# A change to a kernel

A Trainium2 kernel in raw Bass. Each change is traced through the code before it is run; then its result is given, and at the end why.

## The kernel

This version passes the check below.

~~~python
from contextlib import ExitStack
import concourse.bass as bass
from concourse import mybir
ALU = mybir.AluOpType
ACT = mybir.ActivationFunctionType
AXIS = mybir.AxisListType
F32 = mybir.dt.float32
F32R = mybir.dt.float32r
P = 128
def attention_then_channel_filter(nc, x, theta_wT, phi_wT, g_wT, o_w, gamma, taps, out, ring):
    B, C, HW = x.shape
    K = theta_wT.shape[1]
    CG = g_wT.shape[1]
    SIDE = 32
    M = HW // 4
    TAPS = taps.shape[1]
    CT = C // P
    MT = M // P
    HALF = HW // 2
    NT = HALF // P
    MH = M // 2
    R_SHIFT = 3 * K
    SHIFT_ROWS = 2 * 2 * NT
    K_AUG = R_SHIFT + SHIFT_ROWS
    REACH = TAPS // 2
    K_EDGE = 3 * 2 * REACH
    EDGE_LOADS = 3 * 2 * 16
    assert HW == SIDE * SIDE and C == 2 * P and CG == P and K == 32 and HALF == 512
    PAIRS = B // 2
    x_v = x.rearrange("b (t p) n -> b p t n", p=P)
    out_v = out.rearrange("b (t p) n -> b p t n", p=P)
    with ExitStack() as ctx:
        def sb(name, shape, dt=F32):
            return ctx.enter_context(nc.sbuf_tensor(name, shape, dt))
        def sem(name):
            return ctx.enter_context(nc.semaphore(name))
        tp_raw = sb("tp_raw", [P, CT, 2, K])
        g_raw = sb("g_raw", [P, CT, P])
        tp_w = sb("tp_w", [P, CT, 4, K], F32R)
        g_hi_w = sb("g_hi_w", [P, CT, CG], F32R)
        g_lo_w = sb("g_lo_w", [P, CT, CG], F32R)
        o_sb = sb("o_sb", [P, CT, CG])
        gamma_sb = sb("gamma_sb", [P, 1])
        taps_sb = sb("taps_sb", [1, TAPS])
        ring_sb = sb("ring_sb", [1, 2 * C])
        band_rev = sb("band_rev", [P, CT, C])
        band = sb("band", [P, CT, C])
        band_hi = sb("band_hi", [P, CT, C], F32R)
        band_lo = sb("band_lo", [P, CT, C], F32R)
        edge_w = sb("edge_w", [K_EDGE, CT * P], F32R)
        w2 = sb("w2", [P, C])
        w2_hi = sb("w2_hi", [P, C], F32R)
        w2_lo = sb("w2_lo", [P, C], F32R)
        ident = sb("ident", [P, P])
        ident_r = sb("ident_r", [P, P], F32R)
        own_tile = sb("own_tile", [SHIFT_ROWS, 2 * NT, P])
        x_raw = sb("x_raw", [P, 2, CT, HW])
        x_hi = sb("x_hi", [P, 2, CT, HW], F32R)
        x_lo = sb("x_lo", [P, 2, CT, HW], F32R)
        x_edge = sb("x_edge", [K_EDGE, 2, CT, HW], F32R)
        theta_aug = sb("theta_aug", [P, 2, HW], F32R)
        phi_aug = sb("phi_aug", [P, 2, M], F32R)
        thetaphi = sb("thetaphi", [2 * K, 2, HALF])
        thetaphi_rest = sb("thetaphi_rest", [2 * K, 2, HALF])
        phi_pool = sb("phi_pool", [K, M])
        g_pool = sb("g_pool", [P, M])
        g_hi = sb("g_hi", [P, M], F32R)
        g_lo = sb("g_lo", [P, M], F32R)
        value_hi = sb("value_hi", [P, 2, MT, C], F32R)
        value_lo = sb("value_lo", [P, 2, MT, C], F32R)
        neg_max = sb("neg_max", [P, 2 * NT])
        exp_sum = sb("exp_sum", [P, 2 * NT])
        shift_parts = sb("shift_parts", [P, 2 * NT, 2], F32R)
        prob = sb("prob", [P, 2, MT, HALF])
        prob_hi = sb("prob_hi", [P, 2, MT, HALF], F32R)
        prob_lo = sb("prob_lo", [P, 2, MT, HALF], F32R)
        y = sb("y", [P, 2, CT, HW])
        psX = ctx.enter_context(nc.psum_tensor("psX", [P, 2, HALF], F32))
        psZ = ctx.enter_context(nc.psum_tensor("psZ", [P, 2, HALF], F32))
        psY = ctx.enter_context(nc.psum_tensor("psY", [P, 2, HALF], F32))
        psV = ctx.enter_context(nc.psum_tensor("psV", [P, 2, HALF], F32))
        scores_ps = [psX, psZ]
        thetaphi_ps = [psY[:, 0, :], psY[:, 1, :]]
        g_ps = [psV[:, 0, :], psY[:, 0, :]]
        value_ps = psV[:, 1, :]
        out_ps = [[psV[:, 1, :], psV[:, 0, :]], [psY[:, 1, :], psV[:, 0, :]]]
        last_out_ps = [out_ps[0], [psY[:, 1, :], psY[:, 0, :]]]
        w2_ps = psV[:, 1, 0:C]
        shift_ps = psZ[0:SHIFT_ROWS, 0, 0:P]
        ln_sum_ps = psZ[:, 1, 0:2 * NT]
        shift_sum_ps = psZ[:, 1, 2 * NT:4 * NT]
        proj_w_loaded = sem("proj_w_loaded")
        g_w_loaded = sem("g_w_loaded")
        g_w_hi_ready = sem("g_w_hi_ready")
        g_w_ready = sem("g_w_ready")
        o_loaded = sem("o_loaded")
        taps_loaded = sem("taps_loaded")
        ring_zeroed = sem("ring_zeroed")
        ring_filled = sem("ring_filled")
        ring_ready = sem("ring_ready")
        ring_stored = sem("ring_stored")
        band_loaded = sem("band_loaded")
        band_ready = sem("band_ready")
        proj_w_hi_ready = sem("proj_w_hi_ready")
        proj_w_ready = sem("proj_w_ready")
        band_parts_ready = sem("band_parts_ready")
        edge_w_loaded = sem("edge_w_loaded")
        w2_done = sem("w2_done")
        w2_scaled = sem("w2_scaled")
        w2_hi_ready = sem("w2_hi_ready")
        w2_ready = sem("w2_ready")
        ident_zeroed = sem("ident_zeroed")
        ident_ready = sem("ident_ready")
        ident_r_ready = sem("ident_r_ready")
        own_tile_ready = sem("own_tile_ready")
        phi_ones_ready = sem("phi_ones_ready")
        x0_loaded = [sem("x0_loaded0"), sem("x0_loaded1")]
        x_loaded = [sem("x_loaded0"), sem("x_loaded1")]
        x_hi_ready = [sem("x_hi_ready0"), sem("x_hi_ready1")]
        x_lo_ready = [sem("x_lo_ready0"), sem("x_lo_ready1")]
        x_edge_loaded = [sem("x_edge_loaded0"), sem("x_edge_loaded1")]
        thetaphi_done = sem("thetaphi_done")
        thetaphi_rest_ready = sem("thetaphi_rest_ready")
        thetaphi_summed = sem("thetaphi_summed")
        theta_hi_ready = sem("theta_hi_ready")
        theta_lo_ready = sem("theta_lo_ready")
        phi_pooled = sem("phi_pooled")
        phi_hi_ready = sem("phi_hi_ready")
        phi_ready = sem("phi_ready")
        g_done = sem("g_done")
        g_pooled = sem("g_pooled")
        g_hi_ready = sem("g_hi_ready")
        g_lo_ready = sem("g_lo_ready")
        value_done = sem("value_done")
        value_hi_ready = sem("value_hi_ready")
        value_lo_ready = sem("value_lo_ready")
        scores_done = sem("scores_done")
        neg_max_ready = sem("neg_max_ready")
        exp_sum_ready = sem("exp_sum_ready")
        ln_sum_ready = sem("ln_sum_ready")
        shift_ready = sem("shift_ready")
        shift_hi_ready = sem("shift_hi_ready")
        shift_parts_ready = sem("shift_parts_ready")
        shift_rows_done = sem("shift_rows_done")
        shift_rows_ready = sem("shift_rows_ready")
        scoresT_done = sem("scoresT_done")
        prob_ready = sem("prob_ready")
        prob_hi_ready = sem("prob_hi_ready")
        prob_lo_ready = sem("prob_lo_ready")
        x_used = sem("x_used")
        out_done = sem("out_done")
        out_evacuated = [[sem(f"out_evacuated{h}{f}") for f in range(CT)] for h in range(2)]
        y_stored = [sem("y_stored0"), sem("y_stored1")]
        block = ctx.enter_context(nc.Block())
        def upto(per_image, i, par, within):
            return i * (2 * per_image) + (par * per_image + within)
        def following(i, par):
            return (i, 1) if par == 0 else (i + 1, 0)
        def over_images(engine, image):
            image(0, 0)
            image(0, 1)
            with engine.Fori(1, PAIRS - 1) as i:
                image(i, 0)
                image(i, 1)
            image(PAIRS - 1, 0)
            image(PAIRS - 1, 1)
        def is_number(i):
            return isinstance(i, int)
        def has_next(i, par):
            return not (is_number(i) and i == PAIRS - 1 and par == 1)
        def has_next_but_one(i, par):
            return not (is_number(i) and i == PAIRS - 1)
        def is_last(i, par):
            return not has_next(i, par)
        def is_first(i, par):
            return is_number(i) and i == 0 and par == 0
        @block.sync
        def _(sp):
            def load(i, par):
                sp.dma_start(x_raw[:, par], x_v[2 * i + par]).then_inc(x_loaded[par], 16)
            sp.dma_start(x_raw[:, 0, :, 0:HALF], x_v[0][:, :, 0:HALF]).then_inc(x0_loaded[0], 16)
            sp.dma_start(tp_raw[:, :, 0, :], theta_wT.rearrange("(t p) k -> p t k", p=P)).then_inc(proj_w_loaded, 16)
            sp.dma_start(tp_raw[:, :, 1, :], phi_wT.rearrange("(t p) k -> p t k", p=P)).then_inc(proj_w_loaded, 16)
            sp.dma_start(x_raw[:, 0, :, HALF:HW], x_v[0][:, :, HALF:HW]).then_inc(x0_loaded[1], 16)
            sp.dma_start(g_raw[:], g_wT.rearrange("(t p) k -> p t k", p=P)).then_inc(g_w_loaded, 16)
            sp.wait_ge(ring_ready, 1)
            sp.dma_start(ring, ring_sb[0:1, :]).then_inc(ring_stored, 16)
            sp.wait_ge(ring_stored, 16)
            for t in range(CT):
                diagonals = bass.AP(tensor=ring.tensor, offset=t * P, ap=[[1, P], [1, C]])
                sp.dma_start(band_rev[:, t, :], diagonals).then_inc(band_loaded, 16)
            load(0, 1)
            def stack_edges(dst, loaded, parts):
                for n, part in enumerate(parts):
                    for e, rows in enumerate((slice(0, REACH), slice(P - REACH, P))):
                        row = (2 * n + e) * REACH
                        sp.dma_start(dst[row:row + REACH].bitcast(F32), part[rows].bitcast(F32)).then_inc(loaded, 16)
            def x_edges(i, par):
                for h in range(2):
                    sp.wait_ge(x_lo_ready[h], upto(1, i, par, 1))
                stack_edges(x_edge[:, par], x_edge_loaded[par], (x_hi[:, par], x_lo[:, par], x_hi[:, par]))
            x_edges(0, 0)
            sp.wait_ge(band_parts_ready, 2)
            hi, lo = (b[:, :, :].rearrange("p t c -> p (t c)")[:, P:P + CT * P] for b in (band_hi, band_lo))
            stack_edges(edge_w[:, :], edge_w_loaded, (hi, hi, lo))
            def image(i, par):
                if has_next(i, par):
                    x_edges(*following(i, par))
                if has_next_but_one(i, par):
                    for h in range(2):
                        sp.wait_ge(x_lo_ready[h], upto(1, i, par, 1))
                    load(i + 1, par)
                if has_next(i, par):
                    sp.wait_ge(out_evacuated[1][1], upto(1, i, par, 1))
                    sp.dma_start(out_v[2 * i + par], y[:, par]).then_inc(y_stored[par], 16)
                else:
                    for h in range(2):
                        for f in range(CT):
                            cols = slice(h * HALF, (h + 1) * HALF)
                            sp.wait_ge(out_evacuated[h][f], upto(1, i, par, 1))
                            sp.dma_start(out_v[2 * i + par][:, f, cols], y[:, par, f, cols]).then_inc(y_stored[par], 16)
            over_images(sp, image)
            sp.wait_ge(y_stored[0], 16 * PAIRS)
            sp.wait_ge(y_stored[1], 16 * (PAIRS - 1 + 4))
        @block.gpsimd
        def _(pool):
            pool.dma_start(o_sb[:], o_w.rearrange("(t p) k -> p t k", p=P)).then_inc(o_loaded, 16)
            pool.dma_start(gamma_sb[:], gamma.partition_broadcast(P)).then_inc(o_loaded, 16)
            nc.gpsimd.memset(ident[:], 0.0).then_inc(ident_zeroed, 1)
            pool.wait_ge(ident_zeroed, 1)
            nc.gpsimd.affine_select(out=ident[:], in_=ident[:], compare_op=ALU.not_equal, fill=1.0, base=0,
                                    pattern=[[-1, P]], channel_multiplier=1).then_inc(ident_ready, 1)
            nc.gpsimd.memset(own_tile[:], 1.0).then_inc(own_tile_ready, 1)
            pool.wait_ge(own_tile_ready, 1)
            nc.gpsimd.affine_select(out=own_tile[:], in_=own_tile[:], compare_op=ALU.is_ge, fill=0.0, base=0,
                                    pattern=[[-2, 2 * NT], [0, P]], channel_multiplier=1).then_inc(own_tile_ready, 1)
            pool.wait_ge(own_tile_ready, 2)
            nc.gpsimd.affine_select(out=own_tile[:], in_=own_tile[:], compare_op=ALU.is_ge, fill=0.0, base=1,
                                    pattern=[[2, 2 * NT], [0, P]], channel_multiplier=-1).then_inc(own_tile_ready, 1)
            pool.wait_ge(band_loaded, CT * 16)
            nc.gpsimd.tensor_copy(band[:], band_rev[:, :, ::-1]).then_inc(band_ready, 1)
            pool.wait_ge(band_ready, 1)
            nc.gpsimd.tensor_copy(band_hi[:], band[:]).then_inc(band_parts_ready, 1)
            pool.wait_ge(band_parts_ready, 1)
            nc.gpsimd.tensor_tensor(band_lo[:], band[:], band_hi[:].bitcast(F32), ALU.subtract).then_inc(band_parts_ready, 1)
            def x_low_of_half_0(i, par):
                cols = slice(0, HALF)
                pool.wait_ge(x_hi_ready[0], upto(1, i, par, 1))
                nc.gpsimd.tensor_tensor(x_lo[:, par, :, cols], x_raw[:, par, :, cols],
                                        x_hi[:, par, :, cols].bitcast(F32), ALU.subtract).then_inc(x_lo_ready[0], 1)
            def prob_low(i, par, h):
                pool.wait_ge(prob_hi_ready, upto(2, i, par, h + 1))
                nc.gpsimd.tensor_tensor(prob_lo[:, h], prob[:, h], prob_hi[:, h].bitcast(F32),
                                        ALU.subtract).then_inc(prob_lo_ready, 1)
            x_low_of_half_0(0, 1)
            pool.wait_ge(w2_scaled, 1)
            pool.wait_ge(w2_hi_ready, 1)
            nc.gpsimd.tensor_tensor(w2_lo[:], w2[:], w2_hi[:].bitcast(F32), ALU.subtract).then_inc(w2_ready, 1)
            def image(i, par):
                if has_next(i, par):
                    for h in range(2):
                        prob_low(i, par, h)
                if has_next_but_one(i, par):
                    x_low_of_half_0(i + 1, par)
            over_images(pool, image)
        @block.scalar
        def _(act):
            nc.scalar.preload_act_table_set("natural_log_exp_and_others")
            act.dma_start(taps_sb[:], taps).then_inc(taps_loaded, 16)
            def x_high(i, par, h):
                cols = slice(h * HALF, (h + 1) * HALF)
                act.wait_ge(x_loaded[par], 16 * (i + par))
                if not is_number(i) or i > 0:
                    act.wait_ge(x_used, upto(2, i, par, h - 3))
                nc.scalar.copy(x_hi[:, par, :, cols], x_raw[:, par, :, cols]).then_inc(x_hi_ready[h], 1)
            def take_thetaphi_rest(i, par, h):
                act.wait_ge(thetaphi_done, upto(2, i, par, h + 1))
                nc.scalar.copy(thetaphi_rest[:, h, :], thetaphi_ps[h][2 * K:4 * K, :]).then_inc(thetaphi_rest_ready, 1)
            def theta_high(i, par, h):
                act.wait_ge(thetaphi_summed, upto(2, i, par, h + 1))
                for rows in (slice(0, K), slice(K, 2 * K)):
                    nc.scalar.copy(theta_aug[rows, par, h * HALF:(h + 1) * HALF],
                                   thetaphi[0:K, h, :]).then_inc(theta_hi_ready, 1)
            def exp_sums(i, par, h):
                act.wait_ge(neg_max_ready, upto(2, i, par, h + 1))
                tiles = scores_ps[h][:, :, :].rearrange("p a (b m) -> p (a b) m", m=M)
                for t in range(NT):
                    col = h * NT + t
                    last = nc.scalar.activation(tiles[:, t, :], tiles[:, t, :], ACT.Exp,
                                                bias=neg_max[:, col:col + 1], accum_out=exp_sum[:, col:col + 1])
                last.then_inc(exp_sum_ready, 1)
            def ln_sums(i, par):
                act.wait_ge(exp_sum_ready, upto(2, i, par, 2))
                nc.scalar.activation(ln_sum_ps, exp_sum[:], ACT.Ln).then_inc(ln_sum_ready, 1)
            def probabilities(i, par, h):
                act.wait_ge(scoresT_done, upto(2, i, par, h + 1))
                nc.scalar.activation(prob[:, h], scores_ps[h][:, :, :], ACT.Exp).then_inc(prob_ready, 1)
            def probabilities_high(i, par, h):
                nc.scalar.activation(prob_hi[:, h], scores_ps[h][:, :, :], ACT.Exp).then_inc(prob_hi_ready, 1)
            def value_high(i, par):
                act.wait_ge(value_done, upto(1, i, par, 1))
                nc.scalar.copy(value_hi[:, par], value_ps.rearrange("p (t c) -> p t c", t=MT)).then_inc(value_hi_ready, 1)
            def out_of_psum(i, par, h, f):
                act.wait_ge(out_done, upto(4, i, par, 2 * h + f + 1))
                if (h, f) == (0, 0) and not (is_number(i) and i == 0):
                    act.wait_ge(y_stored[par], 16 * i)
                bank = (last_out_ps if is_last(i, par) else out_ps)[h][f]
                nc.scalar.copy(y[:, par, f, h * HALF:(h + 1) * HALF], bank).then_inc(out_evacuated[h][f], 1)
            act.wait_ge(x0_loaded[1], 16)
            nc.scalar.copy(x_hi[:, 0, :, HALF:HW], x_raw[:, 0, :, HALF:HW]).then_inc(x_hi_ready[1], 1)
            for h in range(2):
                take_thetaphi_rest(0, 0, h)
            for h in range(2):
                theta_high(0, 0, h)
            for h in range(2):
                x_high(0, 1, h)
            act.wait_ge(w2_done, 1)
            act.wait_ge(o_loaded, 2 * 16)
            nc.scalar.activation(w2[:], w2_ps, ACT.Identity, scale=gamma_sb[:, 0:1]).then_inc(w2_scaled, 1)
            nc.scalar.activation(w2_hi[:], w2_ps, ACT.Identity, scale=gamma_sb[:, 0:1]).then_inc(w2_hi_ready, 1)
            for h in range(2):
                exp_sums(0, 0, h)
            ln_sums(0, 0)
            for h in range(2):
                take_thetaphi_rest(0, 1, h)
            value_high(0, 0)
            theta_high(0, 1, 0)
            def image(i, par):
                ni, npar = following(i, par)
                ahead = has_next(i, par)
                probabilities(i, par, 0)
                if ahead and not is_first(i, par):
                    take_thetaphi_rest(ni, npar, 0)
                probabilities_high(i, par, 0)
                if ahead and not is_first(i, par):
                    take_thetaphi_rest(ni, npar, 1)
                    theta_high(ni, npar, 0)
                if ahead:
                    theta_high(ni, npar, 1)
                probabilities(i, par, 1)
                probabilities_high(i, par, 1)
                if ahead:
                    exp_sums(ni, npar, 0)
                out_of_psum(i, par, 0, 0)
                if ahead:
                    exp_sums(ni, npar, 1)
                    ln_sums(ni, npar)
                out_of_psum(i, par, 1, 0)
                if ahead:
                    value_high(ni, npar)
                if has_next_but_one(i, par):
                    x_high(i + 1, par, 1)
                out_of_psum(i, par, 1, 1)
            over_images(act, image)
        @block.vector
        def _(dve):
            nc.vector.memset(ring_sb[:], 0.0).then_inc(ring_zeroed, 1)
            nc.vector.memset(phi_aug[R_SHIFT:P, :, :].bitcast(F32), 1.0).then_inc(phi_ones_ready, 1)
            dve.wait_ge(taps_loaded, 16)
            dve.wait_ge(ring_zeroed, 1)
            mid = C - 1 - REACH
            nc.vector.tensor_copy(ring_sb[0:1, 0:REACH], taps_sb[0:1, TAPS - REACH:]).then_inc(ring_filled, 1)
            nc.vector.tensor_copy(ring_sb[0:1, mid + C:2 * C - 1], taps_sb[0:1, 0:REACH]).then_inc(ring_filled, 1)
            nc.vector.tensor_copy(ring_sb[0:1, mid:mid + TAPS], taps_sb[0:1, :]).then_inc(ring_filled, 1)
            dve.wait_ge(ring_filled, 3)
            nc.vector.tensor_scalar_add(ring_sb[0:1, C - 1:C], ring_sb[0:1, C - 1:C], 1.0).then_inc(ring_ready, 1)
            dve.wait_ge(proj_w_loaded, 2 * 16)
            nc.vector.tensor_copy(tp_w[:, :, 0:2], tp_raw[:]).then_inc(proj_w_hi_ready, 1)
            dve.wait_ge(proj_w_hi_ready, 1)
            nc.vector.tensor_tensor(tp_w[:, :, 2:4], tp_raw[:], tp_w[:, :, 0:2].bitcast(F32),
                                    ALU.subtract).then_inc(proj_w_ready, 1)
            def x_high(i, par, h):
                cols = slice(h * HALF, (h + 1) * HALF)
                dve.wait_ge(x_loaded[par], 16 * (i + par))
                if not is_number(i) or i > 0:
                    dve.wait_ge(x_used, upto(2, i, par, h - 3))
                nc.vector.tensor_copy(x_hi[:, par, :, cols], x_raw[:, par, :, cols]).then_inc(x_hi_ready[h], 1)
            def x_low_of_half_1(i, par):
                cols = slice(HALF, HW)
                dve.wait_ge(x_hi_ready[1], upto(1, i, par, 1))
                nc.vector.tensor_tensor(x_lo[:, par, :, cols], x_raw[:, par, :, cols], x_hi[:, par, :, cols].bitcast(F32),
                                        ALU.subtract).then_inc(x_lo_ready[1], 1)
            def pool2(dst, src):
                return nc.vector.tensor_reduce(dst.rearrange("p (r c) -> p r c", c=SIDE // 2),
                                               src.rearrange("p (r a c b) -> p r c a b", a=2, b=2, c=SIDE // 2),
                                               AXIS.XY, ALU.max)
            def sum_thetaphi(i, par, h):
                dve.wait_ge(thetaphi_rest_ready, upto(2, i, par, h + 1))
                nc.vector.tensor_tensor(thetaphi[:, h, :], thetaphi_ps[h][0:2 * K, :], thetaphi_rest[:, h, :],
                                        ALU.add).then_inc(thetaphi_summed, 1)
            def theta_low(i, par, h):
                cols = slice(h * HALF, (h + 1) * HALF)
                dve.wait_ge(theta_hi_ready, upto(4, i, par, 2 * h + 2))
                nc.vector.tensor_tensor(theta_aug[2 * K:3 * K, par, cols], thetaphi[0:K, h, :],
                                        theta_aug[0:K, par, cols].bitcast(F32), ALU.subtract).then_inc(theta_lo_ready, 1)
            def pool_phi(i, par, h):
                dve.wait_ge(thetaphi_summed, upto(2, i, par, h + 1))
                pool2(phi_pool[:, h * MH:(h + 1) * MH], thetaphi[K:2 * K, h, :]).then_inc(phi_pooled, 1)
            def split_phi(i, par):
                dve.wait_ge(phi_pooled, upto(2, i, par, 2))
                for rows in (slice(0, K), slice(2 * K, 3 * K)):
                    nc.vector.tensor_copy(phi_aug[rows, par, :], phi_pool[:]).then_inc(phi_hi_ready, 1)
                dve.wait_ge(phi_hi_ready, upto(2, i, par, 2))
                nc.vector.tensor_tensor(phi_aug[K:2 * K, par, :], phi_pool[:], phi_aug[0:K, par, :].bitcast(F32),
                                        ALU.subtract).then_inc(phi_ready, 1)
            def pool_g(i, par, h):
                dve.wait_ge(g_done, upto(2, i, par, h + 1))
                pool2(g_pool[:, h * MH:(h + 1) * MH], g_ps[h]).then_inc(g_pooled, 1)
            def split_g(i, par):
                dve.wait_ge(g_pooled, upto(2, i, par, 2))
                nc.vector.tensor_copy(g_hi[:], g_pool[:]).then_inc(g_hi_ready, 1)
                dve.wait_ge(g_hi_ready, upto(1, i, par, 1))
                nc.vector.tensor_tensor(g_lo[:], g_pool[:], g_hi[:].bitcast(F32), ALU.subtract).then_inc(g_lo_ready, 1)
            def value_low(i, par):
                dve.wait_ge(value_hi_ready, upto(1, i, par, 1))
                nc.vector.tensor_tensor(value_lo[:, par], value_ps.rearrange("p (t c) -> p t c", t=MT),
                                        value_hi[:, par].bitcast(F32), ALU.subtract).then_inc(value_lo_ready, 1)
            def out_of_psum(i, par):
                dve.wait_ge(out_done, upto(4, i, par, 2))
                if not (is_number(i) and i == 0):
                    dve.wait_ge(y_stored[par], 16 * i)
                nc.vector.tensor_copy(y[:, par, 1, 0:HALF], out_ps[0][1]).then_inc(out_evacuated[0][1], 1)
            def prob_low(i, par, h):
                dve.wait_ge(prob_hi_ready, upto(2, i, par, h + 1))
                nc.vector.tensor_tensor(prob_lo[:, h], prob[:, h], prob_hi[:, h].bitcast(F32),
                                        ALU.subtract).then_inc(prob_lo_ready, 1)
            def maxima(i, par, h):
                dve.wait_ge(scores_done, upto(2, i, par, h + 1))
                tiles = scores_ps[h][:, :, :].rearrange("p a (b m) -> p (a b) m", m=M)
                nc.vector.tensor_reduce(neg_max[:, h * NT:(h + 1) * NT], tiles, AXIS.X, ALU.max,
                                        negate=True).then_inc(neg_max_ready, 1)
            def shifts(i, par):
                dve.wait_ge(ln_sum_ready, upto(1, i, par, 1))
                nc.vector.tensor_tensor(shift_sum_ps, neg_max[:], ln_sum_ps, ALU.subtract).then_inc(shift_ready, 1)
                dve.wait_ge(shift_ready, upto(1, i, par, 1))
                nc.vector.tensor_copy(shift_parts[:, :, 0], shift_sum_ps).then_inc(shift_hi_ready, 1)
                dve.wait_ge(shift_hi_ready, upto(1, i, par, 1))
                nc.vector.tensor_tensor(shift_parts[:, :, 1], shift_sum_ps, shift_parts[:, :, 0].bitcast(F32),
                                        ALU.subtract).then_inc(shift_parts_ready, 1)
            def shift_rows(i, par, h):
                dve.wait_ge(shift_rows_done, upto(1, i, par, 1))
                row = shift_ps[:, :].rearrange("q (o n) -> q o n", o=1).broadcast_to([SHIFT_ROWS, NT, P])
                rows = theta_aug[R_SHIFT:K_AUG, par, :].rearrange("q (t n) -> q t n", n=P)
                tiles = slice(h * NT, (h + 1) * NT)
                nc.vector.tensor_tensor(rows[:, tiles, :], row, own_tile[:, tiles, :],
                                        ALU.mult).then_inc(shift_rows_ready, 1)
            dve.wait_ge(ident_ready, 1)
            nc.vector.tensor_copy(ident_r[:], ident[:]).then_inc(ident_r_ready, 1)
            dve.wait_ge(x0_loaded[0], 16)
            nc.vector.tensor_copy(x_hi[:, 0, :, 0:HALF], x_raw[:, 0, :, 0:HALF]).then_inc(x_hi_ready[0], 1)
            for h in range(2):
                cols = slice(h * HALF, (h + 1) * HALF)
                dve.wait_ge(x_hi_ready[h], 1)
                nc.vector.tensor_tensor(x_lo[:, 0, :, cols], x_raw[:, 0, :, cols], x_hi[:, 0, :, cols].bitcast(F32),
                                        ALU.subtract).then_inc(x_lo_ready[h], 1)
            dve.wait_ge(g_w_loaded, 16)
            nc.vector.tensor_copy(g_hi_w[:], g_raw[:]).then_inc(g_w_hi_ready, 1)
            dve.wait_ge(g_w_hi_ready, 1)
            nc.vector.tensor_tensor(g_lo_w[:], g_raw[:], g_hi_w[:].bitcast(F32), ALU.subtract).then_inc(g_w_ready, 1)
            for h in range(2):
                sum_thetaphi(0, 0, h)
                pool_phi(0, 0, h)
            theta_low(0, 0, 0)
            split_phi(0, 0)
            theta_low(0, 0, 1)
            maxima(0, 0, 0)
            pool_g(0, 0, 0)
            maxima(0, 0, 1)
            pool_g(0, 0, 1)
            x_low_of_half_1(0, 1)
            split_g(0, 0)
            shifts(0, 0)
            sum_thetaphi(0, 1, 0)
            dve.wait_ge(own_tile_ready, 3)
            for h in range(2):
                shift_rows(0, 0, h)
            value_low(0, 0)
            def image(i, par):
                ni, npar = following(i, par)
                if not has_next(i, par):
                    for h in range(2):
                        prob_low(i, par, h)
                    out_of_psum(i, par)
                    return
                if not is_first(i, par):
                    sum_thetaphi(ni, npar, 0)
                pool_phi(ni, npar, 0)
                sum_thetaphi(ni, npar, 1)
                pool_phi(ni, npar, 1)
                theta_low(ni, npar, 0)
                split_phi(ni, npar)
                theta_low(ni, npar, 1)
                pool_g(ni, npar, 0)
                for h in range(2):
                    maxima(ni, npar, h)
                pool_g(ni, npar, 1)
                split_g(ni, npar)
                if has_next_but_one(i, par):
                    x_high(i + 1, par, 0)
                out_of_psum(i, par)
                shifts(ni, npar)
                for h in range(2):
                    shift_rows(ni, npar, h)
                if has_next_but_one(i, par):
                    x_low_of_half_1(i + 1, par)
                value_low(ni, npar)
            over_images(dve, image)
        @block.tensor
        def _(pe):
            def three(dst, w_parts, v_parts, first, last):
                (wh, wl), (vh, vl) = w_parts, v_parts
                nc.tensor.matmul(dst, wh, vh, start=first, stop=False)
                nc.tensor.matmul(dst, wh, vl, start=False, stop=False)
                return nc.tensor.matmul(dst, wl, vh, start=False, stop=last)
            def x_parts(par, t, h):
                cols = slice(h * HALF, (h + 1) * HALF)
                return x_hi[:, par, t, cols], x_lo[:, par, t, cols]
            def theta_phi(i, par, h):
                if h == 0 and not is_first(i, par):
                    pe.wait_ge(g_pooled, upto(2, i, par, 0))
                elif h == 1 and (not is_number(i) or i > 0):
                    pe.wait_ge(out_evacuated[1][0], upto(1, i, par, -1))
                elif h == 1 and par == 1:
                    pe.wait_ge(thetaphi_summed, 2)
                cols = slice(h * HALF, (h + 1) * HALF)
                for part, ready in ((x_hi, x_hi_ready), (x_lo, x_lo_ready)):
                    pe.wait_ge(ready[h], upto(1, i, par, 1))
                    for t in range(CT):
                        last = nc.tensor.matmul(thetaphi_ps[h], tp_w[:, t].rearrange("p a k -> p (a k)"),
                                                part[:, par, t, cols], start=part is x_hi and t == 0,
                                                stop=part is x_lo and t == CT - 1)
                last.then_inc(thetaphi_done, 1)
            def g_projection(i, par, h):
                if h == 0 and (not is_number(i) or i > 0):
                    pe.wait_ge(out_evacuated[1][1], upto(1, i, par, -1))
                elif h == 0 and par == 1:
                    pe.wait_ge(g_pooled, 1)
                if h == 1:
                    pe.wait_ge(thetaphi_summed, upto(2, i, par, 1))
                pe.wait_ge(x_lo_ready[h], upto(1, i, par, 1))
                for t in range(CT):
                    last = three(g_ps[h], (g_hi_w[:, t, :], g_lo_w[:, t, :]), x_parts(par, t, h), t == 0, t == CT - 1)
                last.then_inc(g_done, 1)
            def values(i, par):
                if is_first(i, par):
                    pe.wait_ge(w2_ready, 1)
                else:
                    pe.wait_ge(out_evacuated[0][0], upto(1, i, par, 0))
                pe.wait_ge(g_lo_ready, upto(1, i, par, 1))
                for t in range(MT):
                    tile = slice(t * P, (t + 1) * P)
                    last = three(value_ps[:, t * C:(t + 1) * C], (g_hi[:, tile], g_lo[:, tile]),
                                 (w2_hi[:], w2_lo[:]), True, True)
                last.then_inc(value_done, 1)
            def scores(i, par, h):
                pe.wait_ge(theta_lo_ready, upto(2, i, par, h + 1))
                pe.wait_ge(phi_ready, upto(1, i, par, 1))
                if not is_first(i, par):
                    pe.wait_ge(prob_hi_ready, upto(2, i, par, h - 1))
                tiles = scores_ps[h][:, :, :].rearrange("p a (b m) -> p (a b) m", m=M)
                for t in range(NT):
                    n0 = h * HALF + t * P
                    last = nc.tensor.matmul(tiles[:, t, :], theta_aug[0:R_SHIFT, par, n0:n0 + P],
                                            phi_aug[0:R_SHIFT, par, :], start=True, stop=True)
                last.then_inc(scores_done, 1)
            def shifts_to_rows(i, par):
                pe.wait_ge(shift_parts_ready, upto(1, i, par, 1))
                nc.tensor.matmul(shift_ps, shift_parts[:, :, :].rearrange("p t s -> p (t s)"), ident_r[:],
                                 start=True, stop=True).then_inc(shift_rows_done, 1)
            def scores_transposed(i, par, h):
                pe.wait_ge(shift_rows_ready, upto(2, i, par, h + 1))
                for t in range(MT):
                    last = nc.tensor.matmul(scores_ps[h][:, t, :], phi_aug[0:K_AUG, par, t * P:(t + 1) * P],
                                            theta_aug[0:K_AUG, par, h * HALF:(h + 1) * HALF], start=True, stop=True)
                last.then_inc(scoresT_done, 1)
            def bank(i, par, h, f):
                return (last_out_ps if is_last(i, par) else out_ps)[h][f]
            def filter_x(i, par, h, f):
                if is_first(i, par) and (h, f) == (0, 0):
                    pe.wait_ge(band_parts_ready, 2)
                    pe.wait_ge(edge_w_loaded, EDGE_LOADS)
                if (h, f) == (0, 0):
                    pe.wait_ge(value_lo_ready, upto(1, i, par, 1))
                elif (h, f) == (0, 1):
                    if has_next(i, par):
                        pe.wait_ge(g_pooled, upto(2, *following(i, par), 1))
                    else:
                        pe.wait_ge(out_evacuated[1][1], upto(1, i, par, 0))
                elif (h, f) == (1, 0):
                    if has_next(i, par):
                        pe.wait_ge(thetaphi_summed, upto(2, *following(i, par), 2))
                    else:
                        pe.wait_ge(out_evacuated[1][0], upto(1, i, par, 0))
                elif has_next(i, par):
                    pe.wait_ge(out_evacuated[0][1], upto(1, i, par, 1))
                cols = slice(f * P, (f + 1) * P)
                three(bank(i, par, h, f), (band_hi[:, f, cols], band_lo[:, f, cols]), x_parts(par, f, h), True, False)
                if (h, f) == ((1, 0) if is_last(i, par) else (0, 0)):
                    pe.wait_ge(x_edge_loaded[par], EDGE_LOADS * (i + 1))
                other = 1 - f
                last = nc.tensor.matmul(bank(i, par, h, f), edge_w[:, other * P:(other + 1) * P],
                                        x_edge[:, par, other, h * HALF:(h + 1) * HALF], start=False, stop=False)
                if f == CT - 1:
                    last.then_inc(x_used, 1)
            def add_attention(i, par, h, f, tiles=range(MT)):
                pe.wait_ge(prob_lo_ready, upto(2, i, par, h + 1))
                cols = slice(f * P, (f + 1) * P)
                for t in tiles:
                    last = three(bank(i, par, h, f), (value_hi[:, par, t, cols], value_lo[:, par, t, cols]),
                                 (prob_hi[:, h, t, :], prob_lo[:, h, t, :]), False, t == MT - 1)
                if t == MT - 1:
                    last.then_inc(out_done, 1)
            pe.wait_ge(proj_w_ready, 1)
            for h in range(2):
                theta_phi(0, 0, h)
            pe.wait_ge(g_w_ready, 1)
            g_projection(0, 0, 0)
            pe.wait_ge(o_loaded, 2 * 16)
            pe.wait_ge(band_ready, 1)
            for t in range(CT):
                last = nc.tensor.matmul(w2_ps, o_sb[:, t, :], band[:, t, :], start=t == 0, stop=t == CT - 1)
            last.then_inc(w2_done, 1)
            pe.wait_ge(phi_ones_ready, 1)
            for h in range(2):
                scores(0, 0, h)
            g_projection(0, 0, 1)
            g_projection(0, 1, 0)
            for h in range(2):
                theta_phi(0, 1, h)
            values(0, 0)
            pe.wait_ge(ident_r_ready, 1)
            shifts_to_rows(0, 0)
            def image(i, par):
                ni, npar = following(i, par)
                if is_last(i, par):
                    scores_transposed(i, par, 0)
                    filter_x(i, par, 1, 0)
                    scores_transposed(i, par, 1)
                    filter_x(i, par, 0, 0)
                    filter_x(i, par, 0, 1)
                    filter_x(i, par, 1, 1)
                    for f in range(CT):
                        add_attention(i, par, 0, f)
                    for f in range(CT):
                        add_attention(i, par, 1, f)
                    return
                scores_transposed(i, par, 0)
                if not is_first(i, par):
                    theta_phi(ni, npar, 0)
                scores_transposed(i, par, 1)
                if not is_first(i, par):
                    theta_phi(ni, npar, 1)
                    g_projection(ni, npar, 0)
                filter_x(i, par, 0, 0)
                g_projection(ni, npar, 1)
                filter_x(i, par, 1, 0)
                scores(ni, npar, 0)
                add_attention(i, par, 0, 0, range(0, 1))
                scores(ni, npar, 1)
                add_attention(i, par, 0, 0, range(1, MT))
                filter_x(i, par, 0, 1)
                add_attention(i, par, 0, 1)
                add_attention(i, par, 1, 0)
                values(ni, npar)
                filter_x(i, par, 1, 1)
                shifts_to_rows(ni, npar)
                add_attention(i, par, 1, 1)
            over_images(pe, image)
def kernel(x, L0_conv_theta_w, L0_conv_phi_w, L0_conv_g_w, L0_conv_o_w, L0_conv_gamma, L1_conv_inhibition_filter):
    import numpy as np
    import concourse.bacc as bacc
    from concourse.bass_utils import run_bass_kernel_spmd
    x = np.asarray(x)
    B, C, H, W = x.shape
    arrays = {
        "x": np.ascontiguousarray(x).reshape(B, C, H * W),
        "theta_wT": np.ascontiguousarray(np.asarray(L0_conv_theta_w).T),
        "phi_wT": np.ascontiguousarray(np.asarray(L0_conv_phi_w).T),
        "g_wT": np.ascontiguousarray(np.asarray(L0_conv_g_w).T),
        "o_w": np.ascontiguousarray(np.asarray(L0_conv_o_w)),
        "gamma": np.asarray(L0_conv_gamma).reshape(1),
        "taps": np.asarray(L1_conv_inhibition_filter).reshape(1, -1),
    }
    nc = bacc.Bacc("TRN2", target_bir_lowering=False, num_devices=1)
    aps = [nc.dram_tensor(name, a.shape, mybir.dt.from_np(a.dtype), kind="ExternalInput").ap()
           for name, a in arrays.items()]
    out = nc.dram_tensor("out", (B, C, H * W), F32, kind="ExternalOutput").ap()
    ring = nc.dram_tensor("ring", (1, 2 * C), F32, kind="Internal").ap()
    attention_then_channel_filter(nc, *aps, out, ring)
    got = run_bass_kernel_spmd(nc, [arrays], core_ids=[0])
    return got.results[0]["out"].reshape(B, C, H, W)
~~~

## The check

Each version is built for the chip and then run in the instruction-level simulator with its race detector on. The run must end, and the outputs must be finite and agree with the reference within bounds. A version can fail by a data race, a semaphore race, a deadlock, NaN or inf, wrong values, a read of memory that it has not written, or a refusal by the build. The simulator fills memory that was never written with NaN and refuses most reads of bytes that still belong to an earlier tile. The race detector takes semaphore waits and drains, with what follows from them, as order. Queue order serves between TensorE's matmuls and transposes, except in the row-tile case below; on another engine it does not order a compute instruction's write after an earlier compute instruction's read, whatever the distance. It also counts as data races, when nothing orders them, two engines on one PSUM bank and 32-partition quadrant, reads included; two matmuls from different row tiles of one tiling mode into one bank and quadrant; and two Pool instructions in which different Q7 cores both read or both write the same 16 partitions, the cores being counted from each operand's start partition. A wait on an engine's compute instruction covers its earlier compute instructions. Most reads of SBUF or PSUM bytes last written under another tensor's name are refused, padding included.

## Change 1, to the kernel above

~~~diff
--- before.py
+++ after.py
@@ -149,6 +149,9 @@
         prob_lo_ready = sem("prob_lo_ready")
         x_used = sem("x_used")
         out_done = sem("out_done")
+        last_part_done = sem("last_part_done")
+        last_part_evacuated = [sem("last_part_evacuated0"), sem("last_part_evacuated1")]
+        last_part_stored = [sem("last_part_stored0"), sem("last_part_stored1")]
         out_evacuated = [[sem(f"out_evacuated{h}{f}") for f in range(CT)] for h in range(2)]
         y_stored = [sem("y_stored0"), sem("y_stored1")]
         block = ctx.enter_context(nc.Block())
@@ -172,6 +175,8 @@
             return not (is_number(i) and i == PAIRS - 1)
         def is_last(i, par):
             return not has_next(i, par)
+        def last_part(part):
+            return slice(HALF + part * M, HALF + (part + 1) * M)
         def is_first(i, par):
             return is_number(i) and i == 0 and par == 0
         @block.sync
@@ -214,14 +219,18 @@
                     sp.wait_ge(out_evacuated[1][1], upto(1, i, par, 1))
                     sp.dma_start(out_v[2 * i + par], y[:, par]).then_inc(y_stored[par], 16)
                 else:
-                    for h in range(2):
-                        for f in range(CT):
-                            cols = slice(h * HALF, (h + 1) * HALF)
-                            sp.wait_ge(out_evacuated[h][f], upto(1, i, par, 1))
-                            sp.dma_start(out_v[2 * i + par][:, f, cols], y[:, par, f, cols]).then_inc(y_stored[par], 16)
+                    for h, f in ((0, 0), (0, 1), (1, 0)):
+                        cols = slice(h * HALF, (h + 1) * HALF)
+                        sp.wait_ge(out_evacuated[h][f], upto(1, i, par, 1))
+                        sp.dma_start(out_v[2 * i + par][:, f, cols], y[:, par, f, cols]).then_inc(y_stored[par], 16)
+                    sp.wait_ge(last_part_evacuated[0], 1)
+                    cols = last_part(0)
+                    sp.dma_start(out_v[2 * i + par][:, 1, cols], y[:, par, 1, cols]).then_inc(last_part_stored[0], 16)
             over_images(sp, image)
             sp.wait_ge(y_stored[0], 16 * PAIRS)
-            sp.wait_ge(y_stored[1], 16 * (PAIRS - 1 + 4))
+            sp.wait_ge(y_stored[1], 16 * (PAIRS - 1 + 3))
+            for part in range(2):
+                sp.wait_ge(last_part_stored[part], 16)
         @block.gpsimd
         def _(pool):
             pool.dma_start(o_sb[:], o_w.rearrange("(t p) k -> p t k", p=P)).then_inc(o_loaded, 16)
@@ -350,7 +359,13 @@
                     value_high(ni, npar)
                 if has_next_but_one(i, par):
                     x_high(i + 1, par, 1)
-                out_of_psum(i, par, 1, 1)
+                if ahead:
+                    out_of_psum(i, par, 1, 1)
+                else:
+                    act.wait_ge(last_part_done, 2)
+                    nc.scalar.copy(y[:, par, 1, last_part(1)], last_out_ps[1][1][:, M:2 * M]).then_inc(last_part_evacuated[1], 1)
+                    act.wait_ge(last_part_evacuated[1], 1)
+                    act.dma_start(out_v[2 * i + par][:, 1, last_part(1)], y[:, par, 1, last_part(1)]).then_inc(last_part_stored[1], 16)
             over_images(act, image)
         @block.vector
         def _(dve):
@@ -481,6 +496,8 @@
                     for h in range(2):
                         prob_low(i, par, h)
                     out_of_psum(i, par)
+                    dve.wait_ge(last_part_done, 1)
+                    nc.vector.tensor_copy(y[:, par, 1, last_part(0)], last_out_ps[1][1][:, 0:M]).then_inc(last_part_evacuated[0], 1)
                     return
                 if not is_first(i, par):
                     sum_thetaphi(ni, npar, 0)
@@ -610,6 +627,21 @@
                                  (prob_hi[:, h, t, :], prob_lo[:, h, t, :]), False, t == MT - 1)
                 if t == MT - 1:
                     last.then_inc(out_done, 1)
+            def filter_x_of_last_part(i, par, part):
+                f, other = 1, 0
+                rows, cols = slice(f * P, (f + 1) * P), last_part(part)
+                dst = bank(i, par, 1, f)[:, part * M:(part + 1) * M]
+                three(dst, (band_hi[:, f, rows], band_lo[:, f, rows]),
+                      (x_hi[:, par, f, cols], x_lo[:, par, f, cols]), True, False)
+                nc.tensor.matmul(dst, edge_w[:, other * P:(other + 1) * P], x_edge[:, par, other, cols],
+                                 start=False, stop=False)
+            def add_attention_of_last_part(i, par, part):
+                f = 1
+                rows, m_cols = slice(f * P, (f + 1) * P), slice(part * M, (part + 1) * M)
+                for t in range(MT):
+                    last = three(bank(i, par, 1, f)[:, m_cols], (value_hi[:, par, t, rows], value_lo[:, par, t, rows]),
+                                 (prob_hi[:, 1, t, m_cols], prob_lo[:, 1, t, m_cols]), False, t == MT - 1)
+                last.then_inc(last_part_done, 1)
             pe.wait_ge(proj_w_ready, 1)
             for h in range(2):
                 theta_phi(0, 0, h)
@@ -638,11 +670,13 @@
                     scores_transposed(i, par, 1)
                     filter_x(i, par, 0, 0)
                     filter_x(i, par, 0, 1)
-                    filter_x(i, par, 1, 1)
+                    filter_x_of_last_part(i, par, 0)
                     for f in range(CT):
                         add_attention(i, par, 0, f)
-                    for f in range(CT):
-                        add_attention(i, par, 1, f)
+                    add_attention(i, par, 1, 0)
+                    add_attention_of_last_part(i, par, 0)
+                    filter_x_of_last_part(i, par, 1)
+                    add_attention_of_last_part(i, par, 1)
                     return
                 scores_transposed(i, par, 0)
                 if not is_first(i, par):
~~~

### Trace

1. The hunks in order.
- Five new semaphores: `last_part_done`, `last_part_evacuated[0..1]`, `last_part_stored[0..1]`.
- `last_part(part)`: columns 512:768 for part 0, 768:1024 for part 1 (HALF = 512, M = 1024 // 4 = 256).
- Sync queue: the last image stores three blocks on `y_stored[1]` instead of four, plus part 0 on `last_part_stored[0]`; the final count becomes `16 * (PAIRS - 1 + 3)`, with two new final waits.
- ScalarE: for the last image `out_of_psum(i, par, 1, 1)` is replaced by a copy of `last_out_ps[1][1][:, M:2 * M]` and a store of part 1.
- VectorE: the last image gains a copy of `last_out_ps[1][1][:, 0:M]`.
- TensorE: two new helpers writing column halves of `bank(i, par, 1, 1)`.
- TensorE order of the last image: the (1, 1) block is split into two groups.

2. Which memory. `last_out_ps = [out_ps[0], [psY[:, 1, :], psY[:, 0, :]]]`, so `last_out_ps[1][1]` is `psY[:, 0, :]`: 512 fp32 columns, 2048 bytes per partition, one bank, all 128 partitions. Part 0 is columns 0:256 (bytes 0 to 1023), part 1 is columns 256:512 (bytes 1024 to 2047). Both parts lie in the same bank and in all four quadrants.

3. Loop trips. Every changed instruction stands in a branch where `has_next` is false, which needs `i == PAIRS - 1` and `par == 1`. The first images, the `Fori` trips and image (PAIRS-1, 0) are emitted as before. B is not printed, so counts are in PAIRS; there are 2·PAIRS images.

4. Semaphore counts for the last image. `out_done` stands at 4·(2·PAIRS − 1) on entry. `add_attention` now runs for (0,0), (0,1), (1,0): three increments. The remaining waits are `upto(4, i, par, 1)` and `upto(4, i, par, 3)` on ScalarE and `upto(4, i, par, 2)` on VectorE; the wait for within = 4 left with the removed `out_of_psum(i, par, 1, 1)`. All three are reached. `out_evacuated[1][1]` ends at 2·PAIRS − 1; the last wait on it is `upto(1, i, par, 0)` in `filter_x(i, par, 0, 1)`, which is 2(PAIRS−1) + 1 = 2·PAIRS − 1, met. `y_stored[1]` gets PAIRS − 1 whole-image stores and three block stores, matching `16 * (PAIRS - 1 + 3)`. `last_part_done` goes 1, 2, both from matmuls; the Trainium skill (TensorE: Matmul & The Clock Gate) states that matmuls start and end in program order, so value 1 means part 0. Each `last_part_evacuated` and `last_part_stored` has one increment and one wait. No count hangs.

5. What left with `filter_x(i, par, 1, 1)`. Its waits: for (1,1) the branch is `elif has_next(i, par)`, false here, so none. Its increment: `x_used` for `f == CT - 1`, the final value 4·PAIRS. The highest wait is in `x_high(PAIRS-1, 1, 1)`: `upto(2, PAIRS-1, 1, -2)` = 4(PAIRS−1). The lost increment is never awaited.

6. Is `psY[:, 0, :]` free when `filter_x_of_last_part(i, par, 0)` writes it? Its earlier uses for the last image are `thetaphi_ps[0]` and `g_ps[1]`, the final reader being `pool_g(ni, npar, 1)` on VectorE. `values(ni, npar)`, earlier on TensorE, holds `pe.wait_ge(g_lo_ready, ...)`, raised in `split_g` after `dve.wait_ge(g_pooled, upto(2, i, par, 2))`. That chain orders the read before the write. The edge operand is covered by `pe.wait_ge(x_edge_loaded[par], EDGE_LOADS * (i + 1))` in `filter_x(i, par, 1, 0)`, the first filter call of the last image.

7. Inputs of `add_attention_of_last_part`. It has no wait of its own. `add_attention(i, par, 1, 0)` just before holds `pe.wait_ge(prob_lo_ready, upto(2, i, par, 2))`, which follows `prob_hi_ready` for h = 1; `value_lo_ready` was awaited in `filter_x(i, par, 0, 0)`. Shapes: `value_hi[:, par, t, rows]` is [128, 128], `prob_hi[:, 1, t, m_cols]` is [128, 256], output [128, 256] fp32 inside one bank. Columns agree: `m_cols` 0:256 of half 1 is image column 512:768, the `last_part(0)` used for x.

8. Do the two groups spoil each other's written-bits? The Trainium skill (PSUM — Partial Sum Buffer) states that a first matmul clears the bits, not the data, of the whole bank on the quadrants it writes, so two groups open at once in one bank and quadrant go wrong when both start with such a matmul. Order here: part 0 opens with `start=True`; the calls in between write `psV[:, 1, :]`, `psV[:, 0, :]`, `psY[:, 1, :]`, other banks, with `start=False`; `add_attention_of_last_part(i, par, 0)` closes part 0; only then part 1 issues its `start=True`. Part 0's sums are complete and their data stays. The values would be right on this count.

9. VectorE read against TensorE writes. VectorE: `dve.wait_ge(last_part_done, 1)`, then `tensor_copy` out of `last_out_ps[1][1][:, 0:M]`. TensorE, straight after the matmul that raises `last_part_done` to 1, issues `filter_x_of_last_part(i, par, 1)` (3 + 1 matmuls) and `add_attention_of_last_part(i, par, 1)` (MT = 2, 6 matmuls) into columns 256:512 of the same bank. Does either side wait for the other? Neither helper contains a `pe.wait_ge`; `last_part_evacuated[0]` is awaited only on the sync queue; VectorE never waits for `last_part_done` at 2. The copy is ordered after part 0's matmuls only. The Trainium skill (PSUM — Partial Sum Buffer) states that two engines on one bank and quadrant collide even at disjoint columns, and the check counts that as a data race. Ten matmul writes and one VectorE read of `psY[:, 0, :]`, all four quadrants, have no order between them.

10. ScalarE read against VectorE read. `act.wait_ge(last_part_done, 2)` orders the ScalarE copy of columns 256:512 after all TensorE writes. It holds no wait on `last_part_evacuated[0]`, and TensorE learns nothing of the VectorE copy either, so no chain passes through it. Two engines read the same bank and quadrants unordered, and reads are included in the rule. This is a second race, later in the run.

11. Stores and neighbours. The sync store of part 0 follows `sp.wait_ge(last_part_evacuated[0], 1)`; the ScalarE store follows `act.wait_ge(last_part_evacuated[1], 1)` on the copy's own increment. The five stores cover disjoint regions of `y[:, par]` and `out_v`: channel tile 0 whole, tile 1 columns 0:512, 512:768, 768:1024. The previous store of `y[:, 1]` is awaited earlier on both engines by `wait_ge(y_stored[par], 16 * i)`. VectorE's neighbouring copy writes `y[:, par, 1, 0:HALF]`, disjoint from 512:768. Both new copies read fp32 PSUM into SBUF, legal for those engines, and `act.dma_start` moves SBUF to DRAM without a cast.

12. Weighing. Counts, shapes, written-bits and stores close. The fault of step 9 lacks an ordering edge on every schedule and is met first, in the last image, when part 1's first matmul and the VectorE copy share `psY[:, 0, :]`; step 10's read pair comes after it. The forecast is a data race, a PSUM bank conflict between TensorE and VectorE.

Verdict before the run: it fails with a data race (chance of passing: 4 in 100).

### Result

The version failed with a data race.

~~~text
PsumBankConflict: PSUM bank conflict (core 0): DVE READ(psY) and the earlier PE WRITE(psY) both use PSUM bank 4, partitions 0-31, and nothing orders them: the earlier instruction is PE instruction #1276 and engine DVE is only synchronized with PE instructions through #1266.
Prior Instruction I-1659 :  PE Matmult out=[dt.float32@psY_set+256:[[1024, 128], [1, 256]]] in=[dt.float32r@prob_hi_set+1792:[[2048, 128], [1, 256]], dt.float32r@value_lo_set+896:[[1024, 128], [1, 128]]] start_tensor_calc=False stop_tensor_calc=True tile_size=(128, 128) tile_position=(0, 0)  update:S[last_part_done]++1
Current Instruction I-944 : DVE TensorCopy wait:S[last_part_done]>=1 out=[dt.float32@y_set+3584:[[4096, 128], [1, 256]]] in=[dt.float32@psY_set:[[1024, 128], [1, 256]]]  update:S[last_part_evacuated0]++1
~~~

## Trying a fix

Step 9 found this: `PE instruction #1276` is the part 1 matmul that raises `last_part_done` to 2; DVE is synchronized only through `#1266`, and its `tensor_copy` reads psY bank 4. Giving part 1 a bank of its own also ends step 10's pair and keeps the overlap.

~~~diff
--- before.py
+++ after.py
@@ -86,4 +86,5 @@
         out_ps = [[psV[:, 1, :], psV[:, 0, :]], [psY[:, 1, :], psV[:, 0, :]]]
         last_out_ps = [out_ps[0], [psY[:, 1, :], psY[:, 0, :]]]
+        last_part_ps = [psY[:, 0, 0:M], psX[:, 0, 0:M]]
         w2_ps = psV[:, 1, 0:C]
         shift_ps = psZ[0:SHIFT_ROWS, 0, 0:P]
@@ -364,5 +365,5 @@
                 else:
                     act.wait_ge(last_part_done, 2)
-                    nc.scalar.copy(y[:, par, 1, last_part(1)], last_out_ps[1][1][:, M:2 * M]).then_inc(last_part_evacuated[1], 1)
+                    nc.scalar.copy(y[:, par, 1, last_part(1)], last_part_ps[1]).then_inc(last_part_evacuated[1], 1)
                     act.wait_ge(last_part_evacuated[1], 1)
                     act.dma_start(out_v[2 * i + par][:, 1, last_part(1)], y[:, par, 1, last_part(1)]).then_inc(last_part_stored[1], 16)
@@ -498,5 +499,5 @@
                     out_of_psum(i, par)
                     dve.wait_ge(last_part_done, 1)
-                    nc.vector.tensor_copy(y[:, par, 1, last_part(0)], last_out_ps[1][1][:, 0:M]).then_inc(last_part_evacuated[0], 1)
+                    nc.vector.tensor_copy(y[:, par, 1, last_part(0)], last_part_ps[0]).then_inc(last_part_evacuated[0], 1)
                     return
                 if not is_first(i, par):
@@ -631,5 +632,5 @@
                 f, other = 1, 0
                 rows, cols = slice(f * P, (f + 1) * P), last_part(part)
-                dst = bank(i, par, 1, f)[:, part * M:(part + 1) * M]
+                dst = last_part_ps[part]
                 three(dst, (band_hi[:, f, rows], band_lo[:, f, rows]),
                       (x_hi[:, par, f, cols], x_lo[:, par, f, cols]), True, False)
@@ -640,5 +641,5 @@
                 rows, m_cols = slice(f * P, (f + 1) * P), slice(part * M, (part + 1) * M)
                 for t in range(MT):
-                    last = three(bank(i, par, 1, f)[:, m_cols], (value_hi[:, par, t, rows], value_lo[:, par, t, rows]),
+                    last = three(last_part_ps[part], (value_hi[:, par, t, rows], value_lo[:, par, t, rows]),
                                  (prob_hi[:, 1, t, m_cols], prob_lo[:, 1, t, m_cols]), False, t == MT - 1)
                 last.then_inc(last_part_done, 1)
~~~

Part 1 now accumulates in bank 0 of `psX`, so both copies read banks that no other engine touches by then. The new risk is reuse of `psX`: its last reader, `probabilities_high` for h = 0, raises `prob_hi_ready`, VectorE's `prob_low` waits on that, and `add_attention(i, par, 1, 0)` waits on `prob_lo_ready` before part 1 begins. Counts, shapes and the space total stay the same, so a pass is very likely. Chance of passing: 95 in 100.

The patched version passed the check.

The pass confirms that the one race reported is gone and that the patched version holds no other that the check counts; step 10's read pair was not reported, and no run tested it alone. The patch cures the fault, not run on a chip: it adds no wait, so VectorE can still copy part 0 while TensorE sums part 1. It gives up no part of the change and only takes bank 0 of `psX`, whose scores are spent by then; `psX[:, 1, 0:M]` would serve as well (not run).

## Why change 1 failed

The deciding rule is the one that step 9 takes from the Trainium skill's page PSUM — Partial Sum Buffer. Before the change, the last image's (1, 1) block in this bank had one evacuating reader, ScalarE, held by `out_done` until the block's final matmul. By that page a chip would be harmed when the accesses overlap: status 1004 and mostly wrong read data (not run).

The trace in hindsight. Step 9 decided it: same bank, disjoint columns, a wait at value 1 only. Its ten matmuls match #1276 − #1266, and the message names the last of them, I-1659. Step 12 placed the meeting at part 1's first matmul; that matmul is unordered too, but it is not the one the message reports. Step 2 fixed the bank correctly.

Step 3 is false in "Every changed instruction stands in a branch where `has_next` is false": the changed `y_stored[1]` wait and the two `last_part_stored` waits stand after `over_images(sp, image)`, outside any such branch. Step 4 counted them correctly.

Step 10's ScalarE and VectorE pair holds in the code, but the message does not report it (not run in isolation); in the patched version the two copies read different banks. No step rested on left-out lines; B was carried as PAIRS.

To carry over. When a PSUM output is split into column parts so that one part is evacuated early, work out the 2 KiB bank of each part. If they share a bank and quadrant, each reader must be ordered against the other part's matmuls and against the other engine's read.
